# A change to a kernel

A Trainium2 kernel in raw Bass. Each change is traced through the code before it is run; then its result is given, and at the end why.

## The inputs

The reference program's inputs, by name, type and shape:

~~~text
x: float32 [32, 256, 512]
ctx_512: float32 [32, 256, 256]
L0_xattn_Wq: float32 [512, 512]
L0_xattn_bq: float32 [512]
L0_xattn_Wk: float32 [256, 512]
L0_xattn_bk: float32 [512]
L0_xattn_Wv: float32 [256, 512]
L0_xattn_bv: float32 [512]
L0_xattn_gamma: float32 [512]
L0_xattn_beta: float32 [512]
L1_xattn_Wq: float32 [512, 512]
L1_xattn_bq: float32 [512]
L1_xattn_Wk: float32 [256, 512]
L1_xattn_bk: float32 [512]
L1_xattn_Wv: float32 [256, 512]
L1_xattn_bv: float32 [512]
L1_xattn_Wo: float32 [512, 512]
L1_xattn_bo: float32 [512]
~~~

## The kernel

This version passes the check below. Parts that the changes do not touch are left out, as marked.

~~~python
from contextlib import ExitStack
import concourse.bass as bass
from concourse import mybir
F32 = mybir.dt.float32
F32R = mybir.dt.float32r
ALU = mybir.AluOpType
ACT = mybir.ActivationFunctionType
AX_X = mybir.AxisListType.X
P = 128
BANKS = 8
LOWEST = -3.4028235e38
EPS = 1e-6
FRONT = {"xT", "cT", "rb", "y", "s0", "rs", "wc", "pr"}
def tiles(name, n):
    return [(name, k) for k in range(n)]
STEADY = (tiles("xT", 4) + tiles("cT", 2) + tiles("y", 2) + tiles("nT", 4) + tiles("rb", 1) + tiles("s0", 2)
# ... lines 17 to 21 left out
PREP1C = [("u1", 0), ("wvo", 0), ("bo1", 0), ("wvo", 1)]
# ... lines 23 to 33 left out
BANK = place_banks()
def front_only(order):
    return [t for t in order if t[0] in FRONT]
def insert_after(order, tile, extra):
    at = order.index(tile) + 1
    return order[:at] + extra + order[at:]
FIRST = insert_after(insert_after(insert_after(front_only(STEADY), ("y", 1), PREP1A), ("s0", 1), PREP1B),
# ... lines 41 to 43 left out
BANK["late", 2], BANK["late", 3] = 0, 1
# ... lines 45 to 47 left out
class Iteration:
    def __init__(self, pairs, known, j=None):
        self.pairs, self.known, self.j = pairs, known, j
        self.front = j is not None or known < pairs
        self.back = j is not None or known > 0
        self.parity = known % 2
        self.before_last, self.last = j is None and known == pairs - 1, j is None and known == pairs
    def times(self, per, plus):
        return self.known * per + plus if self.j is None else self.j * (2 * per) + (self.known * per + plus)
    def loads(self):
        n = 16 * (self.known // 2 + 1)
        return n if self.j is None else self.j * 16 + n
    def next_loads(self):
        n = 16 * ((self.known + 1) // 2 + 1)
        return n if self.j is None else self.j * 16 + n
    @property
    def more(self):
        return self.j is not None or self.known < self.pairs - 1
    def fill(self, tile):
        b = BANK[tile]
        def upto(order, end):
            return sum(1 for t in order[:end] if BANK[t] == b)
        if self.j is None and self.known == 0:
            return upto(FIRST, FIRST.index(tile) + 1)
        first, steady = upto(FIRST, len(FIRST)), upto(STEADY, len(STEADY))
        if self.last:
            before = first + (self.known - 2) * steady + upto(BEFORE_LAST, len(BEFORE_LAST))
            return before + upto(LAST, LAST.index(tile) + 1)
        return self.times(steady, first - steady + upto(STEADY, STEADY.index(tile) + 1))
def two_cross_attentions(nc, x, ctx, wq0, bq0, wk0, bk0, wv0, bv0, gamma, beta,
                         wq1, bq1, wk1, bk1, wv1, bv1, wo1, bo1, out):
    S, T, D = x.shape
    M, C = ctx.shape[1:]
    PAIRS = S // 2
    KD, KC = D // P, C // P
    J = 2 * T // P
    RT, RM = T // P, M // P
    SCALE = float(D) ** -0.5
    assert (T, M, D, C) == (256, 256, 512, 256) and wq0.shape == (D, D)
# ... lines 87 to 89 left out
    with ExitStack() as whole:
# ... lines 91 to 94 left out
        def sem(name):
            return whole.enter_context(nc.semaphore(name))
# ... lines 97 to 116 left out
        E0 = sb("e0", [P, 2, RM, T])
# ... lines 118 to 126 left out
        neg0, sum0, rinv0 = (sb(n, [P, J]) for n in ("neg0", "sum0", "rinv0"))
# ... lines 128 to 130 left out
        var_eps = sb("var_eps", [P, J])
        rstd = sb("rstd", [P, J])
        waited = sb("waited", [P, 2])
        minus_half = sb("minus_half", [P, J])
# ... lines 135 to 142 left out
        W = pair("w", [P, 2, RM, T])
        WC = pair("wc", [P, 2, KC, T])
        CT, CN = [CT_even, CT_odd], [CN_even, CN_odd]
        with ExitStack() as stage1:
            wq1_sb = sb("wq1_sb", [P, KD, D], scope=stage1)
            wqT1 = sb("wqT1", [P, KD, D], scope=stage1)
            wk1_sb = sb("wk1_sb", [P, KC, D], scope=stage1)
            wkT1 = sb("wkT1", [P, KD, C], scope=stage1)
            wv1_sb = sb("wv1_sb", [P, KC, D], scope=stage1)
            wvT1 = sb("wvT1", [P, KD, C], scope=stage1)
            wo1_sb = sb("wo1_sb", [P, KD, D], scope=stage1)
            bo1_b = sb("bo1_b", [P, D], scope=stage1)
            bq0_b = sb("bq0_b", [P, D], scope=stage1)
            bk0_b = sb("bk0_b", [P, D], scope=stage1)
            bq1_b = sb("bq1_b", [P, D], scope=stage1)
            bk1_b = sb("bk1_b", [P, D], scope=stage1)
            betaq = sb("betaq", [P, KD], scope=stage1)
            dots = [sb(f"dots{n}", [P, KD + KC + 1], scope=stage1) for n in range(2)]
        NT = pair("nT", [P, KD, J * P])
        Y1 = pair("y1", [P, KC, J * P])
        PT = pair("pt", [P, 2, RM, T])
        PC = pair("pc", [P, 2, KC, T])
        E1 = sb("e1", [P, 2, RT, M])
        R = sb("r", [P, J, D])
        filled = [sem(f"filled{b}") for b in range(BANKS)]
        emptied = [sem(f"emptied{b}") for b in range(BANKS)]
        x_loaded = [sem("x_even_loaded"), sem("x_odd_loaded")]
        ctx_loaded = sem("ctx_loaded")
        last_stored = sem("last_stored")
        ROWS = 4
        rows_in_or_stored = sem("rows_in_or_stored")
        wq0_loaded = [sem(f"wq0_block{k}_loaded") for k in range(KD)]
        loaded = {n: sem(f"{n}_loaded") for n in
                  ("wk0", "wv0", "rows0", "rows1", "cols", "wq1", "wk1", "wv1", "wo1")}
        ident_ready, consts_ready, zeroed = sem("ident_ready"), sem("consts_ready"), sem("zeroed")
        wv0_hi, wv0_ready, gscale_ready = sem("wv0_rounded"), sem("wv0_ready"), sem("gscale_ready")
        dots_ready, u_ready, c_ready = sem("dots_ready"), sem("u_ready"), sem("c_ready")
# ... lines 180 to 186 stand in the diff
        bias_ready, x_biased = sem("bias_ready"), sem("x_biased")
        stats_ready, mv_ready = sem("stats_ready"), sem("mv_ready")
        var_ready, rstd_ready, n_ready = sem("var_ready"), sem("rstd_ready"), sem("n_ready")
        prod_ready, r1_ready = sem("prod_ready"), sem("r1_ready")
        negmx1_ready, neg1_ready, rinv1_ready = sem("negmx1_ready"), sem("neg1_ready"), sem("rinv1_ready")
        scaled_ready, resid_ready = sem("scaled_ready"), sem("resid_ready")
        block = whole.enter_context(nc.Block())
        def at(tile):
            return psum[BANK[tile]]
        def wait_filled(eng, it, name, k=0):
            eng.wait_ge(filled[BANK[name, k]], it.fill((name, k)))
# ... lines 198 to 203 stand in the diff
            iteration(Iteration(PAIRS, 0))
            with eng.Fori(0, (PAIRS - 2) // 2) as j:
                iteration(Iteration(PAIRS, 1, j))
                iteration(Iteration(PAIRS, 2, j))
            iteration(Iteration(PAIRS, PAIRS - 1))
            iteration(Iteration(PAIRS, PAIRS))
        @block.sync
        def _(sp):
            def known_early(it, value):
                if it.j is not None:
                    sp.compute_val(value)
                return value
            def rows_of(t, start):
                return t[bass.ds(start, J * P), :].rearrange("(j p) d -> p j d", p=P)
            def by_partition(v):
                return v.rearrange("(k p) -> p k", p=P)
            for k in range(KD):
                sp.dma_start(wq0_sb[:, k, :], wq0[k * P:(k + 1) * P, :]).then_inc(wq0_loaded[k], 16)
            sp.dma_start(wk0_sb[:], wk0.rearrange("(k p) e -> p k e", p=P)).then_inc(loaded["wk0"], 16)
            for t, v in ((bq0_b, bq0), (bk0_b, bk0)):
                sp.dma_start(t[:], v.partition_broadcast(P)).then_inc(loaded["rows0"], 16)
            sp.dma_start(XN[0][:], rows_of(x_rows, 0)).then_inc(x_loaded[0], 16)
            sp.dma_start(ctxn[:], rows_of(ctx_rows, 0)).then_inc(ctx_loaded, 16)
            sp.dma_start(wv0_sb[:], wv0.rearrange("(k p) e -> p k e", p=P)).then_inc(loaded["wv0"], 16)
            for t, v in ((bv0_b, bv0), (gamma_b, gamma), (beta_b, beta), (bo1_b, bo1)):
                sp.dma_start(t[:], v.partition_broadcast(P)).then_inc(rows_in_or_stored, 16)
            sp.dma_start(wq1_sb[:], wq1.rearrange("(k p) e -> p k e", p=P)).then_inc(loaded["wq1"], 16)
            for t, v in ((bq1_b, bq1), (bk1_b, bk1)):
                sp.dma_start(t[:], v.partition_broadcast(P)).then_inc(loaded["rows1"], 16)
            with nc.allow_non_contiguous_dma("two vectors, one element per partition"):
                for t, v in ((gamma_col, gamma), (bv1_col, bv1)):
                    sp.dma_start(t[:], by_partition(v)).then_inc(loaded["cols"], 16)
            sp.dma_start(wk1_sb[:], wk1.rearrange("(k p) e -> p k e", p=P)).then_inc(loaded["wk1"], 16)
            sp.dma_start(wv1_sb[:], wv1.rearrange("(k p) e -> p k e", p=P)).then_inc(loaded["wv1"], 16)
            sp.dma_start(wo1_sb[:], wo1.rearrange("(k p) e -> p k e", p=P)).then_inc(loaded["wo1"], 16)
            def iteration(it):
                if it.more:
# ... lines 241 to 243 left out
                if it.back and not it.last:
# ... lines 245 to 247 left out
                if it.more:
                    if it.back:
                        sp.wait_ge(n_ready, n_made)
                    sp.dma_start(XN[1 - it.parity][:], rows_of(x_rows, upcoming))\
                        .then_inc(x_loaded[1 - it.parity], 16)
                    sp.wait_ge(filled[BANK["cT", KC - 1]], cT_filled)
                    sp.wait_ge(cn_lo, cn_cut)
                    sp.dma_start(ctxn[:], rows_of(ctx_rows, upcoming)).then_inc(ctx_loaded, 16)
                if it.back and not it.before_last and not it.last:
                    for j in range(J):
                        sp.wait_ge(emptied[BANK["out", j]], out_made[j])
                    sp.dma_start(rows_of(out_rows, finished), R[:]).then_inc(rows_in_or_stored, 16)
                if it.last:
                    for j in range(J):
                        wait_emptied(sp, *((it, "late", j) if j in LATE else (before_last, "out", j)))
# ... lines 263 to 271 left out
        def _(pe):
            def begin(it, name, k=0):
                n = it.fill((name, k))
                if it.j is not None or n > 1:
                    pe.wait_ge(emptied[BANK[name, k]], n - 1)
                return at((name, k))
            def end(mm, name, k=0):
                mm.then_inc(filled[BANK[name, k]], 1)
# ... lines 280 to 285 left out
            def transposes(it, name, k, blocks):
                dst = begin(it, name, k)
                for n, src in enumerate(blocks):
# ... lines 289 to 313 left out
            def prepare0(it):
                pe.wait_ge(ident_ready, 2)
                for k in range(KD):
                    pe.wait_ge(wq0_loaded[k], 16)
                    for e in range(KD):
                        mm = pe.transpose(at(("wqT0", e))[:, k * P:(k + 1) * P], wq0_sb[:, k, e * P:(e + 1) * P],
# ... lines 320 to 336 left out
            def prepare1c(it):
                pe.wait_ge(u_ready, 2)
                spread(it, "u1", terms[1])
# ... lines 340 to 358 left out
            def transpose_n(it):
                pe.wait_ge(n_ready, it.times(J, 0))
# ... lines 361 to 375 left out
            def scores0(it):
# ... lines 377 to 379 left out
                for c in range(KC):
                    wait_emptied(pe, it, "cT", c)
                for b in range(2):
                    dst = begin(it, "s0", b)
                    for mt in range(RM):
                        m0 = b * M + mt * P
                        part = dst[:, mt * T:(mt + 1) * T]
                        terms = []
                        for c in range(KC):
                            terms += passes([h[:, c, m0:m0 + P] for h in ct],
                                            [h[:, c, b * T:(b + 1) * T] for h in Y])
                        mm = product(part, terms)
                    end(mm, "s0", b)
            def scores1(it):
                ct = CT[1 - it.parity]
                for c in range(KC):
                    wait_emptied(pe, it, "y1", c)
                for b in range(2):
                    dst = begin(it, "s1", b)
                    for tt in range(RT):
                        t0 = b * T + tt * P
                        terms = []
                        for c in range(KC):
                            terms += passes([h[:, c, t0:t0 + P] for h in Y1],
                                            [h[:, c, b * M:(b + 1) * M] for h in ct])
                        mm = product(dst[:, tt * M:(tt + 1) * M], terms)
                    end(mm, "s1", b)
            def weigh(it, name, b, cn, probs):
                dst = begin(it, name, b)
                for ct in range(KC):
                    terms = []
                    for mt in range(RM):
                        terms += passes([h[:, b * RM + mt, ct * P:(ct + 1) * P] for h in cn],
                                        [h[:, b, mt, :] for h in probs])
# ... lines 414 to 420 stand in the diff
            def row_sums(it):
                pe.wait_ge(w_lo_added, it.times(1, 1))
                dst = begin(it, "rs")
                end(product(dst[:], [(ones_r[:], W[0][:, :, mt, :]) for mt in range(RM)] + [(ones_r[:], w_lo_sum)]),
                    "rs")
            def transpose_probs(it, b):
                wait_emptied(pe, it, "s1", b)
                transposes(it, "pt", b, [E1[:, b, tt, mt * P:(mt + 1) * P] for mt in range(RM) for tt in range(RT)])
            def apply(it, name, j, source, left, right):
                b, tt = divmod(j, RT)
                if tt == 0:
                    wait_emptied(pe, before_last if name == "late" else it, source, b)
                dst = begin(it, name, j)
                terms = []
                for ct in range(KC):
                    terms += passes([h[:, b, ct, tt * P:(tt + 1) * P] for h in left], [h[:, ct, :] for h in right])
                end(product(dst[:], terms), name, j)
            def iteration(it):
                begin_it = it.j is None and it.known == 0
                if begin_it:
                    prepare0(it)
                if it.front:
                    transpose_inputs(it)
                    project(it, "y", "xT", WQK[0], XT)
                if begin_it:
                    prepare1a(it)
                if it.back:
                    transpose_n(it)
                if it.front:
                    spread_r0(it)
                    scores0(it)
                if begin_it:
                    prepare1b(it)
                if it.back:
# ... lines 455 to 457 left out
                if it.front:
# ... lines 459 to 461 left out
                if it.back:
# ... lines 463 to 465 left out
                if it.front:
# ... lines 467 to 470 left out
                if it.back:
                    transpose_probs(it, 0)
                    transpose_probs(it, 1)
                for b in range(2):
                    if it.front:
                        apply(it, "pr", 2 + b, "wc", WC, WV0)
                    if it.back:
# ... lines 478 to 481 left out
                if it.back:
                    for j in range(LATE[0] if it.before_last else J):
# ... lines 484 to 488 left out
        def _(act):
            def round_bank(it, name, k, dst, bias=None):
                wait_filled(act, it, name, k)
                if bias is not None:
                    i = act.activation(dst, at((name, k))[:], ACT.Identity, bias=bias)
                else:
                    i = act.activation(dst, at((name, k))[:], ACT.Copy)
                i.then_inc(hi[name] if name in hi else prep_hi, 1)
            def copy_bank(it, name, k, dst):
                wait_filled(act, it, name, k)
                act.activation(dst, at((name, k))[:], ACT.Copy).then_inc(emptied[BANK[name, k]], 1)
            def two(t, g):
                return t[:, 2 * g:2 * g + 2, :].rearrange("p k c -> p (k c)")
            def round_weights(it, L, k, scale):
                g, h = divmod(k, 2)
                wait_filled(act, it, f"wqk{L}", g)
                act.activation(WQK[L][0][:, k, :], at((f"wqk{L}", g))[:, h * C:(h + 1) * C], ACT.Copy,
                               scale=scale).then_inc(prep_hi, 1)
            def prepare0(it):
                for e in (0, 2):
                    copy_bank(it, "wqT0", e, wqT0[:, e, :])
                copy_bank(it, "wkT0", 0, two(wkT0, 0))
                for k in range(KD):
                    round_weights(it, 0, k, SCALE)
                copy_bank(it, "u0", 0, u_b[0][:])
                act.wait_ge(c_ready, 1)
            def prepare1a(it):
                for e in range(KD):
                    copy_bank(it, "wqT1", e, wqT1[:, e, :])
                for g in range(2):
                    copy_bank(it, "wkT1", g, two(wkT1, g))
            def prepare1b(it):
                for g in range(2):
                    copy_bank(it, "wvT1", g, two(wvT1, g))
                act.wait_ge(gscale_ready, 1)
                for k in range(KD):
                    round_weights(it, 1, k, gscale[:, k:k + 1])
            def cut_v0(it):
                act.wait_ge(loaded["wv0"], 16)
                act.activation(WV0[0][:], wv0_sb[:], ACT.Copy).then_inc(wv0_hi, 1)
            def prepare1c(it):
                copy_bank(it, "u1", 0, u_b[1][:])
                act.wait_ge(c_ready, 2)
                for c in range(KC):
# ... lines 533 to 551 stand in the diff
                    for tt in range(RT):
                        q = b * RT + tt
                        act.wait_ge(neg1_ready, it.times(J, q + 1 - J))
                        e = act.activation(E1[:, b, tt, :], at(("s1", b))[:, tt * M:(tt + 1) * M], ACT.Exp,
                                           bias=neg1[:, q:q + 1], accum_out=sum1[:, q:q + 1])
                    e.then_inc(emptied[BANK["s1", b]], 1)
# ... lines 558 to 566 stand in the diff
                act.wait_ge(r1_ready, it.times(J, 0))
                act.activation(r1s[:], r1[:], ACT.Identity, bias=ccol[1][:, KC:KC + 1]).then_inc(r1s_ready, 1)
            def next_row_terms0(it):
                for j in range(J):
                    act.wait_ge(xprod_ready, it.times(J, j + 1))
                    act.activation(xprod[:, j, :], xprod[:, j, :], ACT.Copy,
                                   accum_out=r0[:, j:j + 1]).then_inc(r0_ready, 1)
                act.wait_ge(r0_ready, it.times(J, 2 * J))
                act.activation(r0s[:], r0[:], ACT.Identity, bias=ccol[0][:, KC:KC + 1]).then_inc(r0s_ready, 1)
            def halves(t, b):
                return t[:, b].rearrange("p k t -> p (k t)")
            def iteration(it):
                begin_it = it.j is None and it.known == 0
                if begin_it:
                    prepare0(it)
                if it.front:
                    for k in range(KD):
                        round_bank(it, "xT", k, XT[0][:, k, :])
                    for c in range(KC):
                        round_bank(it, "cT", c, CT[it.parity][0][:, c, :])
                    act.wait_ge(ctx_loaded, it.times(16, 16))
                    act.activation(CN[it.parity][0][:], ctxn[:], ACT.Copy).then_inc(hi["cn"], 1)
# ... lines 589 to 595 stand in the diff
                if begin_it:
                    prepare1a(it)
                if it.back:
                    for k in range(KD):
# ... lines 600 to 608 stand in the diff
                    prepare1b(it)
                if it.back:
                    for c in range(KC):
                        round_bank(it, "y1", c, Y1[0][:, c, :], bias=ccol[1][:, c:c + 1])
                if it.front:
                    if begin_it:
                        act.wait_ge(rows_in_or_stored, 16 * ROWS)
                    for b in range(2):
                        round_bank(it, "wc", b, halves(WC[0], b))
                        bias_of_rows(it, b)
                    for j in range(2, J):
                        bias_of_rows(it, j)
                if it.back:
                    softmax1(it)
                if begin_it:
                    prepare1c(it)
                if it.back:
                    for b in range(2):
                        round_bank(it, "pt", b, halves(PT[0], b))
                    for b in range(2):
# ... lines 629 to 634 stand in the diff
            counted = {"prep": 0, "dots": 0}
            def low(it, name, k, dst, high, bias=None, per=0, back=0):
                dve.wait_ge(hi[name], it.times(per, k + 1 - back * per))
                src = at((name, k))[:]
                if bias is not None:
                    i = dve.scalar_tensor_tensor(dst, src, bias, high.bitcast(F32), ALU.add, ALU.subtract)
                else:
                    i = dve.tensor_tensor(dst, src, high.bitcast(F32), ALU.subtract)
                i.then_inc(emptied[BANK[name, k]], 1)
            def low_weights(it, name, k, parts, bank_parts, scales):
                counted["prep"] += len(parts)
                dve.wait_ge(prep_hi, counted["prep"])
                for (high, lo), src, scale in zip(parts, bank_parts, scales):
                    i = dve.scalar_tensor_tensor(lo, src, scale, high.bitcast(F32), ALU.mult, ALU.subtract)
                i.then_inc(emptied[BANK[name, k]], 1)
            def low_wqk(it, L, scale_of):
                for g in range(KD // 2):
                    bank = at((f"wqk{L}", g))
                    low_weights(it, f"wqk{L}", g, [[h[:, 2 * g + n, :] for h in WQK[L]] for n in range(2)],
                                [bank[:, n * C:(n + 1) * C] for n in range(2)],
                                [scale_of(2 * g + n) for n in range(2)])
            def dot(dst, a, b):
                n = counted["dots"]
                counted["dots"] += 1
                if n >= J:
                    dve.wait_ge(dots_ready, n - J + 1)
                i = dve.tensor_tensor_reduce(N[:, n % J, :], a, b, 1.0, 0.0, ALU.mult, ALU.add, dst)
                i.then_inc(dots_ready, 1)
            def dots_done():
                dve.wait_ge(dots_ready, counted["dots"])
            def wq_bk(L, wq, bk):
                for k in range(KD):
                    dot(dots[L][:, k:k + 1], wq[:, k, :], bk[:])
            def wk_bq(L, wk, bq, bk):
                for c in range(KC):
# ... lines 670 to 672 left out
                dve.tensor_scalar(ccol[L], dots[L][:, KD:], SCALE, None, ALU.mult).then_inc(c_ready, 1)
            def prepare0(it):
                for e in (1, 3):
                    wait_filled(dve, it, "wqT0", e)
                    dve.tensor_copy(wqT0[:, e, :], at(("wqT0", e))[:]).then_inc(emptied[BANK["wqT0", e]], 1)
                wait_filled(dve, it, "wkT0", 1)
                dve.tensor_copy(wkT0[:, 2:4, :].rearrange("p k c -> p (k c)"), at(("wkT0", 1))[:])\
                   .then_inc(emptied[BANK["wkT0", 1]], 1)
# ... lines 681 to 687 left out
                dve.tensor_scalar(terms[0][:, :KD], dots[0][:, :KD], SCALE, None, ALU.mult).then_inc(u_ready, 1)
                low_wqk(it, 0, lambda k: SCALE)
            def prepare1a(it):
                dve.wait_ge(loaded["cols"], 16 * 2)
                dve.tensor_scalar(gscale[:], gamma_col[:], SCALE, None, ALU.mult).then_inc(gscale_ready, 1)
                dve.wait_ge(rows_in_or_stored, 16 * ROWS)
                dve.tensor_tensor(bo1_b[:], bo1_b[:], beta_b[:], ALU.add).then_inc(beta_added, 1)
            def cut_v0(it):
                dve.wait_ge(wv0_hi, 1)
                dve.tensor_tensor(WV0[1][:], wv0_sb[:], WV0[0][:].bitcast(F32), ALU.subtract).then_inc(wv0_ready, 1)
            def row_terms1(it):
# ... lines 699 to 703 left out
                dve.tensor_tensor(terms[1][:, :KD], dots[1][:, :KD], gscale[:], ALU.mult).then_inc(u_ready, 1)
                wait_filled(dve, it, "q1")
                dve.tensor_tensor(bq1_b[:], at(("q1", 0))[:], bq1_b[:], ALU.add).then_inc(emptied[BANK["q1", 0]], 1)
# ... lines 707 to 709 left out
                    wait_emptied(dve, it, "wqT1", e)
                    dot(betaq[:, e:e + 1], wqT1[:, e, :], beta_b[:])
                dots_done()
            def prepare1b(it):
                low_wqk(it, 1, lambda k: gscale[:, k:k + 1])
            def column_terms1(it):
                wait_emptied(dve, it, "q1")
                dve.wait_ge(loaded["wk1"], 16)
                wk_bq(1, wk1_sb, bq1_b, bk1_b)
            def finish_beta(it):
                dve.wait_ge(beta_added, 1)
                wait_filled(dve, it, "bo1")
                dve.tensor_tensor(beta_b[:], at(("bo1", 0))[:], bo1_b[:], ALU.add)\
                   .then_inc(emptied[BANK["bo1", 0]], 1)
            def prepare1c(it):
                for c in range(KC):
                    low_weights(it, "wvo", c, [[h[:, c, :] for h in WVO]], [at(("wvo", c))[:]], [1.0])
            def first_row_terms0():
                dve.wait_ge(x_loaded[0], 16)
                wait_emptied(dve, Iteration(PAIRS, 0), "u0")
                for j in range(J):
                    if j:
                        dve.wait_ge(r0_ready, j)
                    dve.tensor_tensor_reduce(RB[:], XN[0][:, j, :], u_b[0][:], 1.0, 0.0, ALU.mult,
                                             ALU.add, r0[:, j:j + 1]).then_inc(r0_ready, 1)
                dve.wait_ge(r0_ready, J)
                dve.tensor_scalar(r0s[:], r0[:], ccol[0][:, KC:KC + 1], None, ALU.add).then_inc(r0s_ready, 1)
            def maxima0(it):
                for b in range(2):
                    if b == 0:
                        wait_emptied(dve, it, "rb")
                    wait_filled(dve, it, "s0", b)
                    dve.memset(waited[:, b:b + 1], 0.0)
                    for mt in range(RM):
                        q = b * RM + mt
# ... lines 745 to 751 stand in the diff
                    wait_filled(dve, it, "s1", b)
                    q = slice(b * RT, (b + 1) * RT)
                    dve.tensor_reduce(negmx1[:, q], at(("s1", b))[:].rearrange("p (t m) -> p t m", t=RT), AX_X,
                                      ALU.max, negate=True).then_inc(negmx1_ready, 1)
                    dve.wait_ge(negmx1_ready, it.times(2, b - 1))
                    for q in range(b * RT, (b + 1) * RT):
                        dve.tensor_scalar(neg1[:, q:q + 1], negmx1[:, q:q + 1], r1s[:, q:q + 1], r1s[:, q:q + 1],
                                          ALU.subtract, ALU.add).then_inc(neg1_ready, 1)
            def normalise0(it):
                for b in range(2):
                    dve.wait_ge(exp0_ready, it.times(2, b + 1))
                    q = slice(b * RM, (b + 1) * RM)
                    dve.reciprocal(rinv0[:, q], sum0[:, q]).then_inc(rinv0_ready, 1)
# ... lines 765 to 774 stand in the diff
                r = residual_of(pair_of or it)
                dve.scalar_tensor_tensor(r[:, j, :], at((name, j))[:], rinv1[:, j:j + 1], r[:, j, :],
                                         ALU.mult, ALU.add).then_inc(emptied[BANK[name, j]], 1)
            def norm_and_output(it):
                xn = XN[it.parity]
                def add(j):
                    wait_filled(dve, it, "pr", j)
                    dve.wait_ge(x_biased, it.times(J, j + 1))
                    dve.tensor_tensor(xn[:, j, :], at(("pr", j))[:], xn[:, j, :], ALU.add)\
                       .then_inc(emptied[BANK["pr", j]], 1)
                def statistics(j):
                    wait_emptied(dve, it, "pr", j)
                    dve.bn_stats(stats[:, j, :], xn[:, j, :]).then_inc(stats_ready, 1)
                def aggregate(b):
                    for j in range(b * RT, (b + 1) * RT):
                        dve.bn_aggr(mv[:, j, :], stats[:, j, :]).then_inc(mv_ready, 1)
                    dve.wait_ge(mv_ready, it.times(J, (b + 1) * RT))
                    q = slice(b * RT, (b + 1) * RT)
                    dve.tensor_scalar(var_eps[:, q], mv[:, q, 1], EPS, None, ALU.add).then_inc(var_ready, 1)
                def normalise(j):
                    dve.wait_ge(rstd_ready, it.times(2, j // RT + 1))
                    dve.tensor_scalar(N[:, j, :], xn[:, j, :], mv[:, j, 0:1], rstd[:, j:j + 1], ALU.subtract,
                                      ALU.mult).then_inc(n_ready, 1)
                def cut_pc(b):
                    low(it, "pc", b, halves(PC[1], b), halves(PC[0], b), per=2, back=1)
                def cut_pt(b):
                    low(it, "pt", b, halves(PT[1], b), halves(PT[0], b), per=2, back=1)
                if it.front:
                    add(0)
                    statistics(0)
                    add(1)
                if it.back:
                    cut_pt(0)
                    cut_pt(1)
                if it.front:
                    statistics(1)
                if it.back:
# ... lines 812 to 815 left out
                if it.front:
                    dve.wait_ge(stats_ready, it.times(J, RT))
# ... lines 818 to 820 left out
                if it.back:
                    cut_pc(0)
                if it.front:
                    if it.back:
# ... lines 825 to 830 left out
                if it.before_last:
                    dve.wait_ge(stats_ready, it.times(J, J))
                    aggregate(1)
                if it.back:
                    cut_pc(1)
                if it.before_last:
                    normalise(2)
                    normalise(3)
                if it.back:
                    dve.wait_ge(rinv1_ready, it.times(1, 0))
                    output(it, 0)
                    if it.front and not it.before_last:
                        dve.wait_ge(stats_ready, it.times(J, J))
                    output(it, 1)
                if it.front and not it.before_last:
                    if not it.back:
                        dve.wait_ge(stats_ready, it.times(J, J))
                    aggregate(1)
                    if not it.back:
                        finish_beta(it)
                if it.back and not it.before_last:
                    output(it, 2)
                if it.front and not it.before_last:
                    normalise(2)
                    normalise(3)
                if it.back and not it.before_last:
# ... lines 857 to 859 left out
            def iteration(it):
                begin_it = it.j is None and it.known == 0
                if begin_it:
                    prepare0(it)
                if it.front:
# ... lines 865 to 875 left out
                if it.back:
                    for k in range(KD):
                        low(it, "nT", k, NT[1][:, k, :], NT[0][:, k, :], per=KD, back=1)
                if it.front:
# ... lines 880 to 882 left out
                if it.front:
# ... lines 884 to 886 left out
                if it.back:
                    for c in range(KC):
                        low(it, "y1", c, Y1[1][:, c, :], Y1[0][:, c, :], bias=ccol[1][:, c:c + 1], per=KC, back=1)
                if it.front:
                    wait_filled(dve, it, "rs")
                    for j in range(J):
                        q = slice(j * P, (j + 1) * P)
                        i = dve.tensor_tensor_reduce(halves(E0, 0)[:, q], at(("rs", 0))[:, q], ident[:], 1.0, 0.0,
                                                     ALU.mult, ALU.add, rs[:, j:j + 1])
                    i.then_inc(emptied[BANK["rs", 0]], 1)
                    for b in range(2):
                        low(it, "wc", b, halves(WC[1], b), halves(WC[0], b), per=2)
                if begin_it:
                    prepare1b(it)
                    column_terms1(it)
                if it.last:
                    output(it, 2, "late", before_last)
                if it.back:
                    maxima1(it)
                if it.last:
                    output(it, 3, "late", before_last)
                norm_and_output(it)
                if begin_it:
                    prepare1c(it)
            run(dve, iteration)
        @block.gpsimd
        def _(pool):
            pool.memset(ones_r[:].bitcast(F32), 1.0).then_inc(consts_ready, 1)
            pool.memset(ident[:], 0.0).then_inc(ident_ready, 1)
            pool.wait_ge(ident_ready, 1)
            pool.affine_select(out=ident[:], in_=ident[:], compare_op=ALU.not_equal, fill=1.0, base=0,
                               pattern=[[-1, P]], channel_multiplier=1).then_inc(ident_ready, 1)
            pool.memset(minus_half[:], -0.5).then_inc(consts_ready, 1)
            pool.wait_ge(consts_ready, 2)
            def cut_ctx(it):
                pool.wait_ge(hi["cn"], it.times(1, 1))
                pool.tensor_tensor(CN[it.parity][1][:], ctxn[:], CN[it.parity][0][:].bitcast(F32), ALU.subtract)\
                    .then_inc(cn_lo, 1)
            def bv_wo():
                pool.wait_ge(loaded["wo1"], 16)
                pool.wait_ge(loaded["cols"], 16 * 2)
                pool.wait_ge(u_ready, 2)
                pool.tensor_tensor(wq1_sb[:], wo1_sb[:], bv1_col[:].unsqueeze(2).to_broadcast([P, KD, D]), ALU.mult)\
                    .then_inc(bvwo_ready, 1)
                for half in (2, 1):
# ... lines 932 to 947 stand in the diff
                    wait_emptied(pool, it, "u0")
                wait_filled(pool, it, "y", KC - 1)
                pool.wait_ge(x_loaded[1 - it.parity], it.next_loads())
                for j in range(J):
# ... lines 952 to 958 stand in the diff
                xn = XN[it.parity]
                for j in range(J):
                    pool.wait_ge(bias_ready, it.times(J, j + 1))
                    pool.tensor_tensor(xn[:, j, :], bias[j], xn[:, j, :], ALU.add).then_inc(x_biased, 1)
            def scale_n(it):
                if not it.last:
                    pool.wait_ge(rows_in_or_stored, it.times(16, 16 * (ROWS - 1)))
                r = residual_of(it)
                for j in range(J):
                    pool.wait_ge(n_ready, it.times(J, j + 1 - J))
                    pool.tensor_tensor(r[:, j, :], N[:, j, :], gamma_b[:], ALU.mult).then_inc(scaled_ready, 1)
            def add_beta(it, blocks):
                r = residual_of(it)
                for j in blocks:
                    pool.wait_ge(scaled_ready, it.times(J, j + 1 - J))
# ... lines 974 to 999 stand in the diff
                    wait_emptied(pool, it, "u1")
                    wait_emptied(pool, it, "bo1")
                else:
                    iteration(it)
            run(pool, guarded)
_INS = ['x', 'ctx_512', 'L0_xattn_Wq', 'L0_xattn_bq', 'L0_xattn_Wk', 'L0_xattn_bk', 'L0_xattn_Wv', 'L0_xattn_bv',
        'L0_xattn_gamma', 'L0_xattn_beta', 'L1_xattn_Wq', 'L1_xattn_bq', 'L1_xattn_Wk', 'L1_xattn_bk',
        'L1_xattn_Wv', 'L1_xattn_bv', 'L1_xattn_Wo', 'L1_xattn_bo']
def kernel(**inputs):
    import numpy as _np
    import concourse.bacc as _bacc
    from concourse import mybir as _mybir
    from concourse.bass_utils import run_bass_kernel_spmd as _run
    nc = _bacc.Bacc("TRN2", target_bir_lowering=False, num_devices=1)
    arrays, args = {}, []
    for name in _INS:
        a = _np.ascontiguousarray(inputs[name])
        arrays[f"in_{name}_dram"] = a
        args.append(nc.dram_tensor(f"in_{name}_dram", a.shape, _mybir.dt.from_np(a.dtype), kind="ExternalInput").ap())
    args.append(nc.dram_tensor("out_0_dram", inputs['x'].shape, _mybir.dt.float32, kind="ExternalOutput").ap())
    two_cross_attentions(nc, *args)
    r = _run(nc, [arrays], core_ids=[0])
    return r.results[0]["out_0_dram"]
~~~

## The check

Each version is built for the chip and then run in the instruction-level simulator with its race detector on. The run must end, and the outputs must be finite and agree with the reference within bounds. A version can fail by a data race, a semaphore race, a deadlock, NaN or inf, wrong values, a read of memory that it has not written, or a refusal by the build. The simulator fills memory that was never written with NaN and refuses most reads of bytes that still belong to an earlier tile. The race detector takes semaphore waits and drains, with what follows from them, as order. Queue order serves between TensorE's matmuls and transposes, except in the row-tile case below; on another engine it does not order a compute instruction's write after an earlier compute instruction's read, whatever the distance. It also counts as data races, when nothing orders them, two engines on one PSUM bank and 32-partition quadrant, reads included; two matmuls from different row tiles of one tiling mode into one bank and quadrant; and two Pool instructions in which different Q7 cores both read or both write the same 16 partitions, the cores being counted from each operand's start partition. A wait on an engine's compute instruction covers its earlier compute instructions. Most reads of SBUF or PSUM bytes last written under another tensor's name are refused, padding included.

## Change 1, to the kernel above

~~~diff
--- before.py
+++ after.py
@@ -180,7 +180,7 @@
         bvwo_ready, beta_added = sem("bvwo_ready"), sem("beta_added_to_bo")
         prep_hi = sem("prep_hi")
         hi = {n: sem(f"{n}_hi_ready") for n in ("xT", "cT", "cn", "y", "w", "wc", "nT", "y1", "pt", "pc")}
-        cn_lo, w_lo, w_lo_added = sem("cn_lo_ready"), sem("w_lo_ready"), sem("w_lo_added")
+        cn_lo, w_lo_added = sem("cn_lo_ready"), sem("w_lo_added")
         r0_ready, r0s_ready, exp0_ready = sem("r0_ready"), sem("r0s_ready"), sem("exp0_ready")
         xprod_ready, r1s_ready = sem("xprod_ready"), sem("r1s_ready")
         neg0_ready, rinv0_ready = sem("neg0_ready"), sem("rinv0_ready")
@@ -198,6 +198,8 @@
         def wait_emptied(eng, it, name, k=0):
             eng.wait_ge(emptied[BANK[name, k]], it.fill((name, k)))
         before_last = Iteration(PAIRS, PAIRS - 1)
+        def probs0(b, mt):
+            return at(("s0", b))[:, mt * T:(mt + 1) * T]
         def residual_of(it):
             return XN[1 - before_last.parity] if it.last else R
         def run(eng, iteration):
@@ -414,7 +416,7 @@
                     mm = product(dst[:, ct * T:(ct + 1) * T], terms)
                 end(mm, name, b)
             def weigh0(it, b):
-                pe.wait_ge(w_lo, it.times(2 * RM, (b + 1) * RM))
+                wait_emptied(pe, it, "s0", b)
                 if b == 0:
                     pe.wait_ge(cn_lo, it.times(1, 1))
                 weigh(it, "wc", b, CN[it.parity], W)
@@ -533,19 +535,18 @@
                     round_bank(it, "wvo", c, WVO[0][:, c, :])
             def softmax0(it):
                 for b in range(2):
-                    act.wait_ge(neg0_ready, it.times(2, b + 1))
                     for mt in range(RM):
                         q = b * RM + mt
-                        if mt == RM - 1:
-                            wait_emptied(act, it, "s0", b)
-                        e = act.activation(E0[:, b, mt, :], E0[:, b, mt, :], ACT.Exp, scale=-1.0,
+                        if mt == 0:
+                            act.wait_ge(neg0_ready, it.times(2, b + 1))
+                        e = act.activation(probs0(b, mt), E0[:, b, mt, :], ACT.Exp, scale=-1.0,
                                            bias=neg0[:, q:q + 1], accum_out=sum0[:, q:q + 1])
                     e.then_inc(exp0_ready, 1)
                 for b in range(2):
                     act.wait_ge(rinv0_ready, it.times(2, b + 1))
                     for mt in range(RM):
                         q = b * RM + mt
-                        act.activation(W[0][:, b, mt, :], E0[:, b, mt, :], ACT.Copy,
+                        act.activation(W[0][:, b, mt, :], probs0(b, mt), ACT.Copy,
                                        scale=rinv0[:, q:q + 1]).then_inc(hi["w"], 1)
             def softmax1(it):
                 for b in range(2):
@@ -558,9 +559,9 @@
             def bias_of_rows(it, j):
                 wait_emptied(act, it, "rs")
                 act.activation(bias[j], bv0_b[:], ACT.Copy, scale=rs[:, j:j + 1]).then_inc(bias_ready, 1)
-            def row_terms(it, blocks):
+            def row_terms(it, blocks, back):
                 for j in blocks:
-                    act.wait_ge(prod_ready, it.times(J, j + 1 - J))
+                    act.wait_ge(prod_ready, it.times(J, j + 1 - back * J))
                     act.activation(prod[j % 2][:], prod[j % 2][:], ACT.Copy,
                                    accum_out=r1[:, j:j + 1]).then_inc(r1_ready, 1)
             def shifted_row_terms(it):
@@ -589,7 +590,8 @@
                     if begin_it:
                         cut_v0(it)
                 if it.back:
-                    row_terms(it, (0, 1))
+                    row_terms(it, (2, 3), 1)
+                    shifted_row_terms(it)
                 if it.front:
                     for c in range(KC):
                         round_bank(it, "y", c, Y[0][:, c, :], bias=ccol[0][:, c:c + 1])
@@ -600,9 +602,6 @@
                         round_bank(it, "nT", k, NT[0][:, k, :])
                 if it.front:
                     copy_bank(it, "rb", 0, RB[:])
-                if it.back:
-                    row_terms(it, (2, 3))
-                    shifted_row_terms(it)
                 if it.front:
                     softmax0(it)
                 if begin_it:
@@ -629,6 +628,8 @@
                         round_bank(it, "pc", b, halves(PC[0], b))
                 if it.more:
                     next_row_terms0(it)
+                if it.front:
+                    row_terms(it, (0, 1), 0)
             run(act, iteration)
         @block.vector
         def _(dve):
@@ -745,7 +746,7 @@
                         i = dve.tensor_tensor_reduce(E0[:, b, mt, :], at(("s0", b))[:, mt * T:(mt + 1) * T],
                                                      RB[:, b * T:(b + 1) * T], -1.0, -LOWEST, ALU.add, ALU.min,
                                                      neg0[:, q:q + 1])
-                        i.then_inc(*((emptied[BANK["s0", b]], 1) if mt == RM - 1 else (neg0_ready, 1)))
+                    i.then_inc(neg0_ready, 1)
             def maxima1(it):
                 dve.wait_ge(r1s_ready, it.times(1, 0))
                 for b in range(2):
@@ -765,10 +766,11 @@
                 for b in range(2):
                     for mt in range(RM):
                         q = b * RM + mt
-                        dve.wait_ge(hi["w"], it.times(2 * RM, q + 1))
-                        dve.scalar_tensor_tensor(W[1][:, b, mt, :], E0[:, b, mt, :], rinv0[:, q:q + 1],
-                                                 W[0][:, b, mt, :].bitcast(F32), ALU.mult, ALU.subtract)\
-                           .then_inc(w_lo, 1)
+                        if mt == 0:
+                            dve.wait_ge(hi["w"], it.times(2 * RM, (b + 1) * RM))
+                        i = dve.scalar_tensor_tensor(W[1][:, b, mt, :], probs0(b, mt), rinv0[:, q:q + 1],
+                                                     W[0][:, b, mt, :].bitcast(F32), ALU.mult, ALU.subtract)
+                    i.then_inc(emptied[BANK["s0", b]], 1)
             def output(it, j, name="out", pair_of=None):
                 wait_filled(dve, it, name, j)
                 dve.wait_ge(resid_ready, (pair_of or it).times(J, j + 1 - J))
@@ -932,16 +934,15 @@
                     pool.wait_ge(bvwo_ready, 3 - half)
                     pool.tensor_tensor(wq1_sb[:, 0:half, :], wq1_sb[:, 0:half, :], wq1_sb[:, half:2 * half, :],
                                        ALU.add).then_inc(bvwo_ready, 1)
-            def rstds(it):
-                for b in range(2):
-                    pool.wait_ge(var_ready, it.times(2, b + 1))
-                    q = slice(b * RT, (b + 1) * RT)
-                    pool.tensor_tensor(rstd[:, q], var_eps[:, q], minus_half[:, q], ALU.pow).then_inc(rstd_ready, 1)
-            def row_products(it, blocks):
+            def rstd_of(it, b):
+                pool.wait_ge(var_ready, it.times(2, b + 1))
+                q = slice(b * RT, (b + 1) * RT)
+                pool.tensor_tensor(rstd[:, q], var_eps[:, q], minus_half[:, q], ALU.pow).then_inc(rstd_ready, 1)
+            def row_products(it, blocks, back):
                 for j in blocks:
-                    pool.wait_ge(n_ready, it.times(J, j + 1 - J))
+                    pool.wait_ge(n_ready, it.times(J, max(j, blocks[-1]) + 1 - back * J))
                     if j >= 2:
-                        pool.wait_ge(r1_ready, it.times(J, j - 1 - J))
+                        pool.wait_ge(r1_ready, it.times(J, j - 1 - back * J))
                     pool.tensor_tensor(prod[j % 2][:], N[:, j, :], u_b[1][:], ALU.mult).then_inc(prod_ready, 1)
             def next_column_products(it):
                 if it.j is None and it.known == 0:
@@ -952,7 +953,7 @@
                     pool.tensor_tensor(xprod[:, j, :], XN[1 - it.parity][:, j, :], u_b[0][:], ALU.mult)\
                         .then_inc(xprod_ready, 1)
             def add_w_lo(it):
-                pool.wait_ge(w_lo, it.times(2 * RM, 2 * RM))
+                wait_emptied(pool, it, "s0", 1)
                 pool.tensor_tensor(w_lo_sum.rearrange("p (b t) -> p b t", b=2), W[1][:, :, 0, :].bitcast(F32),
                                    W[1][:, :, 1, :].bitcast(F32), ALU.add).then_inc(w_lo_added, 1)
             def add_bias(it):
@@ -974,26 +975,27 @@
                     pool.tensor_tensor(r[:, j, :], r[:, j, :], beta_b[:], ALU.add).then_inc(resid_ready, 1)
             def iteration(it):
                 if it.back:
-                    row_products(it, (0, 1))
+                    row_products(it, (2, 3), 1)
                 if it.front:
                     cut_ctx(it)
                 if it.back:
-                    row_products(it, (2, 3))
                     scale_n(it)
                 if it.more:
                     next_column_products(it)
                 if it.front:
                     add_w_lo(it)
                 if it.back:
-                    add_beta(it, (0, 1))
+                    add_beta(it, range(J))
                 if it.j is None and it.known == 0:
                     bv_wo()
                 if it.front:
                     add_bias(it)
-                if it.back:
-                    add_beta(it, (2, 3))
-                if it.front:
-                    rstds(it)
+                    rstd_of(it, 0)
+                    if it.before_last:
+                        rstd_of(it, 1)
+                    row_products(it, (0, 1), 0)
+                    if not it.before_last:
+                        rstd_of(it, 1)
             def guarded(it):
                 if it.j is None and it.known == 0:
                     iteration(it)
~~~

### Trace

1. Hunks in order.
 - Semaphores: `w_lo` is dropped.
 - `probs0(b, mt)` is added, a view of half a bank of tile s0.
 - `weigh0`: waits for `emptied` of s0 instead of `w_lo`.
 - `softmax0`: the exponentials go to PSUM (`probs0`), no longer in place in E0. The wait on neg0_ready moves, and the `emptied` wait goes. W[0] is made from `probs0`.
 - `row_terms`: takes `back`. (2,3) moves to the start of the next iteration, (0,1) to the end of the own one.
 - `maxima0`: one neg0_ready per b, and no `emptied`.
 - `normalise0`: reads `probs0`; one `emptied` of s0 per b.
 - Pool: `rstd_of`, `row_products` with `back`, `add_w_lo` on `emptied`, and `iteration` reordered. `guarded` is untouched.

2. neg0_ready counts. Per iteration there are two increments, one after each b. ACT waits `it.times(2, b + 1)`: 1 and 2 in pair 0, 3 and 4 in pair 1. The increment sits on the mt=1 instruction, and a wait on it covers mt=0. So when ACT writes `probs0(b, 0)`, both DVE reads of that bank are finished and both E0 slices exist. `act.wait_ge(neg0_ready, it.times(2, b + 1))` at mt=0 orders them.

3. Does DVE meet ACT on a bank of s0 later? The sequence is: ACT exponentials, `e.then_inc(exp0_ready, 1)`; DVE waits for that, makes rinv0; ACT waits for rinv0_ready and reads its own exponentials back. The rinv0 wait includes exp0_ready, so ACT's read after its own write is ordered. DVE then waits `hi["w"]` to `(b + 1) * RM`: 2 and 4, both ACT reads of bank b. Only after that does DVE read PSUM. No two engines touch one s0 bank together, given that the two tiles have different banks.

4. Operand rules. The ACT write to PSUM is fp32, which the Trainium skill's PSUM page allows. The DVE `scalar_tensor_tensor` has one tensor from PSUM, W[0] from SBUF and a pointer scalar: one PSUM tensor input, so legal.

5. `emptied` counts. Each s0 tile has one increment before and after, now on the last DVE read. PE's `weigh0` and Pool's `add_w_lo` wait for it; it comes after the W[1] writes of that b, and through `hi["w"]` after the W[0] writes. For Pool, tile (s0, 1) covers b=0 as earlier work of DVE. The reuse of rinv0 by DVE a pair later is closed by `dve.wait_ge(hi[name], ...)` in `low` of wc, which lies behind PE's `weigh0`.

6. Could the later `emptied` deadlock? In pair 0 PE runs `prepare1b` after `scores0`, and DVE's `row_terms1` waits for q1. If q1 shares a bank with s0 and `row_terms1` stands before `normalise0`, PE would wait for DVE and DVE for PE. `place_banks`, PREP1B and lines 880 to 886 are left out, so this stays undecided.

7. Row products across iterations, J=4. In pair 1's iteration with back=1: j=2 waits n_ready for 4*1+4-4=4 and r1_ready for 4+1-4=1; j=3 waits n_ready 4, r1_ready 2. At the iteration's end with back=0: j=0 and 1 wait n_ready for 4+2=6. ACT's prod_ready waits are 3 and 4 for (2,3), then 5 and 6 for (0,1). These match the increment order 1, 2 (pair 0), 3, 4, 5, 6. In the last iteration there is no front, so only (2,3) of the last pair remains.

8. Is prod[0] overwritten for j=0 before ACT has read j=2 of the pair before? No r1_ready wait is taken at j < 2. But n_ready 6 lies behind DVE's `maxima1`, which waits for r1s_ready `it.times(1, 0)`, and `shifted_row_terms` waits r1_ready `it.times(J, 0)`=4 first. Ordered.

9. Pool order against DVE. `add_beta(it, range(J))` needs only scaled_ready. `rstd_of(it, 0)` stands before the n_ready wait for blocks 0 and 1, whose normalise waits only for rstd_ready `times(2, 1)`. `rstd_of(it, 1)` follows. That gives no cycle, provided `normalise(0)` and `normalise(1)` stand before `aggregate(1)`; those lines are left out.

10. What else does the moved product read? `pool.tensor_tensor(prod[j % 2][:], N[:, j, :], u_b[1][:], ALU.mult)` reads u_b[1]. Its writer is ACT: `copy_bank(it, "u1", 0, u_b[1][:])` in `prepare1c`, which increments `emptied` of u1's bank. Pool's wait for that write is in `guarded`: for known == 0 it calls `iteration(it)` and only afterwards `wait_emptied(pool, it, "u1")`. Before the change, the first `row_products` was in iteration 1 (under `it.back`), behind that wait. Now `row_products(it, (0, 1), 0)` is under `it.front`, so iteration 0 executes it, before the wait.

11. Does another wait close this? Pool's waits in iteration 0 before the product are hi["cn"], u0 emptied, y filled, x loaded, s0 emptied, the waits of `bv_wo` (wo1 and cols loaded, u_ready, bvwo_ready), bias_ready, var_ready and n_ready >= 2.
 - bias_ready comes from `bias_of_rows`, which ACT issues before `prepare1c`.
 - u_ready is from DVE before the spread of u1: PE's `prepare1c` itself starts with `pe.wait_ge(u_ready, 2)`.
 - n_ready and var_ready come from DVE, which in pair 0 needs pr filled, x_biased and rstd_ready. The pr tiles use wc, with ACT's wc rounding, again ahead of `prepare1c` on ACT.

12. Could pr come after u1 on PE? After the printed `for j in range(LATE[0] ...)` loop there are five unseen lines up to ACT's function, with room for a `prepare1c` call; its exact place is not shown. Either way a filled pr proves at most that u1 was filled, not that ACT copied it. The printed DVE code has one link to PREP1C, `finish_beta` on bo1. That too is a fill by PE, and it stands after `aggregate(1)`, next to normalise 2 and 3. A shared bank might add an edge, but no printed line shows one.

13. What would it look like? ACT can copy u1 while DVE still runs pr additions, statistics and normalisation, so the product probably finds written bytes at simulated time. If not, it is an uninitialised read, of bytes that hold the NaN fill. In both cases ACT's write of u_b[1] and Pool's read have no semaphore path between them, and the race detector judges by order, not by time.

14. Weighing: the PSUM exponentials are closed by neg0_ready, exp0_ready and hi["w"]. The possible bank deadlock of step 6 depends on hidden placement. The missing order on u_b[1] in iteration 0 follows from printed lines and holds on every schedule they show. The forecast is a data race between ACT's copy into u_b[1] and Pool's first row product; an uninitialised read is the lesser alternative.

Verdict before the run: it fails with a data race (chance of passing: 8 in 100).

### Result

The version failed with a data race.

~~~text
RaceCondition: Single-core race (core 0)
READ(u1_b) without proper synchronization with prior op WRITE(u1_b) which is Activation instruction #46, but this READ is only synchronized with Activation instructions through #45.
Prior Instruction I-1753 : ACT Activation wait:S[filled3]>=5 out=[dt.float32@u1_b_set:[[512, 128], [1, 512]]] in=[dt.float32@bank3_set:[[512, 128], [1, 512]], 0, 1, 0] func=ActivationFunctionType.Copy  update:S[emptied3]++1
Current Instruction I-2881 :  PL TensorTensor wait:S[n_ready]>=2 out=[dt.float32@prod0_set:[[512, 128], [1, 512]]] in=[dt.float32@n_set:[[2048, 128], [1, 512]], dt.float32@u1_b_set:[[512, 128], [1, 512]]] op=AluOpType.mult  update:S[prod_ready]++1
~~~

## Trying a fix

Steps 10 to 13 found this fault: I-1753 is ACT's `copy_bank` of u1, whose signal is emptied3, and I-2881 is Pool's first product at n_ready>=2. Pool needs its u1 wait before that product in iteration 0, so the wait moves there from `guarded`.

~~~diff
--- before.py
+++ after.py
@@ -994,4 +994,6 @@
                     if it.before_last:
                         rstd_of(it, 1)
+                    if it.j is None and it.known == 0:
+                        wait_emptied(pool, it, "u1")
                     row_products(it, (0, 1), 0)
                     if not it.before_last:
@@ -1000,5 +1002,4 @@
                 if it.j is None and it.known == 0:
                     iteration(it)
-                    wait_emptied(pool, it, "u1")
                     wait_emptied(pool, it, "bo1")
                 else:
~~~

Pool now waits for emptied3>=5, ACT's own increment, before it first reads u_b[1]; later products inherit that order. The risk is a cycle: rstd_of(it, 1) now stands behind the wait. The u1 fill would have to depend on normalise 2 or 3, which PREP1C's order makes unlikely, though its placement is left out. A later race in the reordered iterations may also have been hidden. Chance of passing: 84 in 100.

The patched version passed the check.

The run confirms the moved wait and shows that the feared cycle, a guess at the left-out placement of PREP1C, does not arise; it was not run on a chip. The patch cures the fault and keeps the whole change. In iteration 0 the product has to wait for the u1 copy; `rstd_of(it, 1)` behind it now waits too, though it does not read `u_b[1]`. Removing the wait in `guarded` was not tested alone.

## Why change 1 failed

Deciding rule: the check orders engines only through semaphore waits and drains, as stated with it. Before the change, Pool's first `row_products` ran in iteration 1, behind the u1 wait in `guarded`, and that wait protected Pool's reads of `u_b[1]`.

The Trainium skill's architecture page calls engines independent and unsynchronised access to one memory a real hazard, so a chip could read stale `u_b[1]`; not run.

The trace in hindsight. The forecast was right, by the real cause. Steps 10 and 11 decided it.

Step 12 is false in "has one link to PREP1C, `finish_beta` on bo1": DVE's `prepare1c` also takes `("wvo", c)` through `low_weights`, and PREP1C lists wvo twice. That code runs after `norm_and_output`, so the finding stands. Step 9's "`rstd_of(it, 1)` follows" does not hold in the iteration before the last, where it stands ahead of the row products; the finding does not rest on it.

Steps 6, 9 and 12 rested on left-out lines. The patched version keeps the lines behind the possible deadlock of step 6 and the proviso of step 9, so no deadlock arises there in the simulator.

To carry over. When work is moved from a later iteration into the first one, list the one-time waits that used to stand between them, and check for each operand that its set-up write is still ordered before the moved read.
